# A change to a kernel

A Trainium2 kernel in Tile for eight cores. Each change is traced through the code before it is run; then its result is given, and at the end why.

## The inputs

From the reference program:

~~~python
kernel_name = 'mk_flamingo_gated_d1_seqx_r4_e62d9c'
~~~

The reference program's inputs, by name, type and shape, before any split over the cores:

~~~text
x: bfloat16 [32, 128, 256]
ctx_1024: bfloat16 [32, 128, 256]
g_xattn: bfloat16 [1]
g_ffn: bfloat16 [1]
L0_xattn_Wt: bfloat16 [128, 128]
L0_xattn_Wp: bfloat16 [128, 128]
L0_xattn_Wg: bfloat16 [128, 128]
L0_xattn_Wz: bfloat16 [8, 16, 16]
L0_xattn_gamma: bfloat16 [128]
L0_xattn_beta: bfloat16 [128]
L0_ffn_Wq: bfloat16 [512, 256]
L0_ffn_keys: bfloat16 [4, 128, 2, 64]
L0_ffn_down_embed: bfloat16 [4096, 256]
L0_ffn_up_embed: bfloat16 [4096, 256]
L0_ffn_Wg: bfloat16 [1024, 256]
L0_ffn_Wu: bfloat16 [1024, 256]
L0_ffn_Wd: bfloat16 [256, 1024]
~~~

## The kernel

This version passes the check below.

~~~python
import concourse.bass as bass
from concourse import mybir
BF = mybir.dt.bfloat16
F32 = mybir.dt.float32
U32 = mybir.dt.uint32
U16 = mybir.dt.uint16
ALU = mybir.AluOpType
AF = mybir.ActivationFunctionType
AX = mybir.AxisListType
PSUM = bass.MemoryType.PSUM
P = 128
NB = 4
D = 256
NIX = 32
EPS = 1e-5
def input_shard_spec():
    s = (("core_a", "core_b", "hbm"), None, None)
    return {"x": s, "ctx_1024": s}
def kernel(tc, ins, outs):
    nc = tc.nc
    out = outs[0]
    V, S, T, G = nc.vector, nc.scalar, nc.tensor, nc.gpsimd
    RG = [list(range(8))]
    ET = mybir.EngineType
    with tc.tile_pool(name="const", bufs=1) as cp, tc.tile_pool(name="work", bufs=2) as wp:
        xr = ins["x"].rearrange("b c d -> c b d")
        cr = ins["ctx_1024"].rearrange("b c d -> c b d")
        xt = [cp.tile([P, 2, D], BF, name="xt%d" % i) for i in range(2)]
        ct = [cp.tile([P, 2, D], BF, name="ct%d" % i) for i in range(2)]
        wx = cp.tile([P, 3, P], BF, name="wx")
        wz = cp.tile([P, 16], BF, name="wz")
        gam = cp.tile([P, 4], BF, name="gam")
        nc.sync.dma_start(out=xt[0][:], in_=xr[:, 0:2])
        S.dma_start(out=wz[:], in_=ins["L0_xattn_Wz"].rearrange("g o c -> (g o) c"))
        nc.sync.dma_start(out=ct[0][:], in_=cr[:, 0:2])
        S.dma_start(out=wx[:, 0, :], in_=ins["L0_xattn_Wt"][:, :])
        nc.sync.dma_start(out=wx[:, 1, :], in_=ins["L0_xattn_Wp"][:, :])
        S.dma_start(out=wx[:, 2, :], in_=ins["L0_xattn_Wg"][:, :])
        nc.sync.dma_start(out=xt[1][:], in_=xr[:, 2:4])
        nc.sync.dma_start(out=ct[1][:], in_=cr[:, 2:4])
        keysT = cp.tile([P, 512], BF, name="keysT")
        wq = cp.tile([P, 4, D], BF, name="wq")
        for p in range(2):
            nc.sync.dma_start(
                out=wq[p * 64:(p + 1) * 64],
                in_=ins["L0_ffn_Wq"][p * 256:(p + 1) * 256, :].rearrange("(h n) d -> n h d", h=4),
            )
        nc.sync.dma_start_transpose(out=keysT[:], in_=ins["L0_ffn_keys"].rearrange("h k p n -> (h k) (p n)"))
        dnT = [cp.tile([P, 2, 2048], BF, name="dnT%d" % q) for q in range(2)]
        for q in range(2):
            nc.sync.dma_start_transpose(out=dnT[q][:], in_=ins["L0_ffn_down_embed"][q * 2048:(q + 1) * 2048, :])
        wgfT = cp.tile([P, 2, 1024], BF, name="wgfT")
        wufT = cp.tile([P, 2, 1024], BF, name="wufT")
        nc.sync.dma_start_transpose(out=wgfT[:], in_=ins["L0_ffn_Wg"][:, :])
        nc.sync.dma_start_transpose(out=wufT[:], in_=ins["L0_ffn_Wu"][:, :])
        wdT = cp.tile([P, 8, D], BF, name="wdT")
        nc.sync.dma_start_transpose(out=wdT[:], in_=ins["L0_ffn_Wd"][:, :])
        up = cp.tile([P, NIX, D], BF, name="up")
        nc.sync.dma_start(out=up[:], in_=ins["L0_ffn_up_embed"].rearrange("(a p) d -> p a d", p=P))
        mhalf = cp.tile([P, 8], F32, name="mhalf")
        G.memset(mhalf[:], -0.5)
        ones = cp.tile([P, P], BF, name="ones")
        G.memset(ones[:], 1.0)
        spun = cp.tile([P, 256], BF, name="spun")
        V.memset(spun[:], 0.0)
        warm = cp.tile([P, 2], F32, name="warm")
        S.activation(warm[:, 0:1], mhalf[:, 0:1], AF.Silu)
        ident = cp.tile([P, P], BF, name="ident")
        G.affine_select(out=ident[:], in_=ones[:], pattern=[[-1, P]], compare_op=ALU.is_equal, fill=0.0,
                        base=0, channel_multiplier=1)
        gm = cp.tile([P, 8, 16], BF, name="gm")
        G.affine_select(out=gm[:], in_=ones[:].rearrange("p (a b) -> p a b", b=16), pattern=[[-16, 8], [0, 16]],
                        compare_op=ALU.is_ge, fill=0.0, base=0, channel_multiplier=1)
        G.affine_select(out=gm[:], in_=gm[:], pattern=[[16, 8], [0, 16]],
                        compare_op=ALU.is_ge, fill=0.0, base=15, channel_multiplier=-1)
        for c, n in ((2, "g_xattn"), (3, "g_ffn")):
            G.dma_start(out=gam[:, c:c + 1], in_=ins[n].rearrange("(o c) -> o c", o=1).to_broadcast([P, 1]))
        for c, n in ((0, "gamma"), (1, "beta")):
            G.dma_start(out=gam[:, c:c + 1], in_=ins["L0_xattn_" + n].rearrange("(c o) -> c o", o=1))
        gm16 = cp.tile([P, P], F32, name="gm16")
        gth = cp.tile([P, 2], F32, name="gth")
        tgg = cp.tile([P, 2], F32, name="tgg")
        hnc = [cp.tile([P, D], F32, name="hnc%d" % b) for b in range(NB)]
        hnT = [cp.tile([P, 2, 2 * P], BF, name="hnT%d" % i) for i in range(2)]
        AT = cp.tile([P, 2, 1024], BF, name="AT")
        sil = [cp.tile([P, NIX, 2 * P], BF, name="sil%d" % i) for i in range(2)]
        aT = [cp.tile([P, 8, 2 * P], BF, name="aT%d" % i) for i in range(2)]
        mine = [cp.tile([P, D], BF, name="mine%d" % b) for b in range(3)]
        every = [cp.tile([P, 8, D], BF, name="every%d" % b) for b in range(NB)]
        last_m = [cp.tile([P, P], BF, name="last_m%d" % c) for c in range(2)]
        with tc.tile_pool(name="psm", bufs=3, space=PSUM) as pm:
            pw_cm = tc.tile_pool(name="ps1", bufs=1, space=PSUM)
            ps = pw_cm.__enter__()
            wxT = cp.tile([P, 2, P], BF, name="wxT")
            w2T = cp.tile([P, P], BF, name="w2T")
            def fold_pg():
                ptr = pm.tile([P, 2, P], BF, name="mm")
                for i in range(2):
                    T.transpose(ptr[:, i, :], wx[:, 1 + i, :], ident[:])
                S.activation(wxT[:], ptr[:], AF.Copy)
            wzbT = cp.tile([P, P], BF, name="wzbT")
            def fold_z():
                wzbd = cp.tile([P, 8, 16], BF, name="wzbd")
                V.tensor_tensor(out=wzbd[:], in0=gm[:], in1=wz[:].unsqueeze(1).to_broadcast([P, 8, 16]), op=ALU.mult)
                ptr2 = pm.tile([P, P], BF, name="mm")
                T.transpose(ptr2[:], wzbd[:].rearrange("p a b -> p (a b)"), ident[:])
                S.activation(wzbT[:], ptr2[:], AF.Copy)
            def fold_t():
                pw2 = pm.tile([P, P], F32, name="mm")
                T.matmul(pw2[:], lhsT=wx[:, 0, :], rhs=wzbT[:], start=True, stop=True)
                S.activation(w2T[:], pw2[:], AF.Copy)
            class Pair:
                def __init__(self, hf):
                    self.hf, self.x2, self.c2 = hf, xt[hf], ct[hf]
                def new(self, shape, name, dt=F32):
                    t = cp.tile(shape, dt, name="%s_%d" % (name, self.hf))
                    setattr(self, name, t)
                    return t
                def rsqrt(self, name, var):
                    ve = self.new([P, 2], "ve" + name)
                    V.tensor_scalar(ve[:], var, EPS, None, op0=ALU.add)
                    G.tensor_tensor(out=self.new([P, 2], name)[:], in0=ve[:], in1=mhalf[:, :2], op=ALU.pow)
                def x_stats(self):
                    st, mv = self.new([P, 2, 6], "st"), self.new([P, 2, 2], "mv")
                    for i in range(2):
                        V.bn_stats(st[:, i, :], self.x2[:, i, :])
                    for i in range(2):
                        V.bn_aggr(mv[:, i, :], st[:, i, :])
                    self.rsqrt("rs", mv[:, :, 1])
                def x_shift(self):
                    V.scalar_tensor_tensor(out=self.new([P, 2], "nb")[:], in0=self.mv[:, :, 0], scalar=-1.0, in1=self.rs[:],
                                           op0=ALU.mult, op1=ALU.mult)
                def x_norm(self, i):
                    if i == 0:
                        self.new([P, 2, D], "xn", BF)
                    S.activation(self.xn[:, i, :], self.x2[:, i, :], AF.Identity, bias=self.nb[:, i:i + 1], scale=self.rs[:, i:i + 1])
                def p_mm(self):
                    self.pp = ps.tile([P, 2, D], F32, name="pp")
                    T.matmul(self.pp[:], lhsT=wxT[:, 0, :], rhs=self.xn[:], start=True, stop=True)
                def g_mm0(self):
                    self.pg = ps.tile([P, 2, D], F32, name="pg")
                    T.matmul(self.pg[:], lhsT=wxT[:, 1, :], rhs=self.c2[:], start=True, stop=True)
                def g_mm1(self):
                    S.activation(self.new([P, 2, D], "gsb")[:], self.pg[:], AF.Copy)
                def y_mm(self):
                    self.py = ps.tile([P, 2, D], F32, name="py%d" % self.hf)
                    T.matmul(self.py[:], lhsT=w2T[:], rhs=self.c2[:], start=True, stop=True)
                def zt_(self):
                    zt = self.new([P, 2, D], "z")
                    S.activation(zt[:], self.c2[:], AF.Copy, scale=gth[:, 0:1])
                def z_(self):
                    G.tensor_tensor(out=self.z[:], in0=self.z[:], in1=self.x2[:], op=ALU.add)
                def y_stats(self):
                    sp = self.new([P, 2, 3], "sp")
                    sty, mvy = self.new([P, 2, 6], "sty"), self.new([P, 2, 2], "mvy")
                    for i in range(2):
                        V.bn_stats(sty[:, i, :], self.py[:, i, :])
                    for i in range(2):
                        V.bn_aggr(mvy[:, i, :], sty[:, i, :])
                def y_sums(self):
                    sp, mvy = self.sp, self.mvy
                    V.tensor_copy(sp[:, :, 1], mvy[:, :, 0])
                    V.tensor_tensor(out=sp[:, :, 2], in0=mvy[:, :, 0], in1=mvy[:, :, 0], op=ALU.mult)
                    V.tensor_tensor(out=sp[:, :, 2], in0=sp[:, :, 2], in1=mvy[:, :, 1], op=ALU.add)
                def att(self):
                    sp = self.sp
                    for i in range(2):
                        jk = wp.tile([P, D], BF, name="jk")
                        V.scalar_tensor_tensor(out=jk[:], in0=self.pp[:, i, :], scalar=2.0, in1=self.gsb[:, i, :],
                                               op0=ALU.mult, op1=ALU.mult, accum_out=sp[:, i, 0:1])
                def sums(self):
                    self.pgs = pm.tile([P, 2, 3], F32, name="mm")
                    T.matmul(self.pgs[:], lhsT=gm16[:], rhs=self.sp[:], start=True, stop=True)
                def a_var(self):
                    gs, t1, t2 = self.new([P, 2, 3], "gs"), self.new([P, 2], "t1"), self.new([P, 2], "t2")
                    V.tensor_copy(gs[:], self.pgs[:])
                    V.tensor_tensor(out=t1[:], in0=gs[:, :, 1], in1=gs[:, :, 1], op=ALU.mult)
                    V.tensor_tensor(out=t2[:], in0=gs[:, :, 0], in1=gs[:, :, 0], op=ALU.mult)
                    V.tensor_tensor(out=t1[:], in0=gs[:, :, 2], in1=t1[:], op=ALU.subtract)
                    V.tensor_tensor(out=t2[:], in0=t1[:], in1=t2[:], op=ALU.mult)
                    self.rsqrt("rv", t2[:])
                def h_(self):
                    sc = self.new([P, 2], "sc")
                    V.scalar_tensor_tensor(out=sc[:], in0=self.gs[:, :, 0], scalar=tgg[:, 0:1], in1=self.rv[:], op0=ALU.mult, op1=ALU.mult)
                    sth, mvh = self.new([P, 2, 6], "sth"), self.new([P, 2, 2], "mvh")
                    for i in range(2):
                        b = 2 * self.hf + i
                        V.scalar_tensor_tensor(out=hnc[b][:], in0=self.py[:, i, :], scalar=sc[:, i:i + 1], in1=self.z[:, i, :],
                                               op0=ALU.mult, op1=ALU.add)
                    for i in range(2):
                        V.bn_stats(sth[:, i, :], hnc[2 * self.hf + i][:])
                    for i in range(2):
                        V.bn_aggr(mvh[:, i, :], sth[:, i, :])
                    self.rsqrt("rs2", mvh[:, :, 1])
                    cb = self.new([P, 2], "cb")
                    V.tensor_tensor(out=cb[:], in0=sc[:], in1=self.gs[:, :, 1], op=ALU.mult)
                    V.tensor_scalar(cb[:], cb[:], -1.0, tgg[:, 1:2], op0=ALU.mult, op1=ALU.add)
                def h_norm(self):
                    nb2 = self.new([P, 2], "nb2")
                    V.scalar_tensor_tensor(out=nb2[:], in0=self.mvh[:, :, 0], scalar=-1.0, in1=self.rs2[:], op0=ALU.mult, op1=ALU.mult)
                    hns = []
                    for i in range(2):
                        hn = wp.tile([P, D], BF, name="hn")
                        S.activation(hn[:], hnc[2 * self.hf + i][:], AF.Identity, bias=nb2[:, i:i + 1], scale=self.rs2[:, i:i + 1])
                        hns.append(hn)
                    for i in range(2):
                        hn = hns[i]
                        pt = pm.tile([P, 2, P], BF, name="mm")
                        for k in range(2):
                            T.transpose(pt[:, k, :], hn[:, k * P:(k + 1) * P], ident[:])
                        S.activation(hnT[self.hf][:, :, i * P:(i + 1) * P], pt[:], AF.Copy)
                def h_shift(self):
                    for i in range(2):
                        b = 2 * self.hf + i
                        G.tensor_scalar(hnc[b][:], hnc[b][:], self.cb[:, i:i + 1], None, op0=ALU.add)
            def fold_keys():
                for dc in range(2):
                    for p in range(2):
                        pa = pm.tile([P, 512], F32, name="mm")
                        for h in range(4):
                            T.matmul(pa[:, h * P:(h + 1) * P], lhsT=wq[p * 64:(p + 1) * 64, h, dc * P:(dc + 1) * P],
                                     rhs=keysT[p * 64:(p + 1) * 64, h * P:(h + 1) * P], start=True, stop=True)
                        S.activation(AT[:, dc, p * 512:(p + 1) * 512], pa[:], AF.Copy)
            sims = {}
            def score(b):
                if b == 0:
                    halves = [ps.tile([P, 512], F32, name=n) for n in ("pg", "pp")]
                    keep = [h[:].rearrange("p (h k) -> p h k", k=P) for h in halves]
                else:
                    sim = cp.tile([P, 8, P], F32, name="sim%d" % b)
                    keep = [sim[:, 0:4, :], sim[:, 4:8, :]]
                for hf in range(2):
                    pS = halves[hf] if b == 0 else pm.tile([P, 512], F32, name="mm")
                    for k in range(2):
                        T.matmul(pS[:], lhsT=hnT[b // 2][:, k, (b % 2) * P:(b % 2 + 1) * P],
                                 rhs=AT[:, k, hf * 512:(hf + 1) * 512], start=(k == 0), stop=(k == 1))
                    if b:
                        S.activation(keep[hf], pS[:], AF.Copy)
                sims[b] = keep
            def down(pr, u0, u1):
                for u in range(u0, u1):
                    pw = pm.tile([P, 2, 256], F32, name="mm")
                    for i in range(2):
                        ix = 2 * u + i
                        for k in range(2):
                            T.matmul(pw[:, i], lhsT=dnT[ix // 16][:, k, (ix % 16) * P:(ix % 16 + 1) * P], rhs=hnT[pr][:, k, :],
                                     start=(k == 0), stop=(k == 1))
                    S.activation(sil[pr][:, 2 * u:2 * u + 2, :], pw[:], AF.Silu)
            def mlp(pr, u0, u1):
                for u in range(u0, u1):
                    ev = []
                    for w, f, n in ((wgfT, AF.Silu, "sg"), (wufT, AF.Copy, "su")):
                        pw = pm.tile([P, 2, 256], F32, name="mm")
                        for i in range(2):
                            c = 2 * u + i
                            for k in range(2):
                                T.matmul(pw[:, i], lhsT=w[:, k, c * P:(c + 1) * P], rhs=hnT[pr][:, k, :],
                                         start=(k == 0), stop=(k == 1))
                        e = wp.tile([P, 2, 256], BF, name=n, bufs=4)
                        S.activation(e[:], pw[:], f)
                        ev.append(e)
                    gated.append((pr, u, ev))
            gated = []
            def gate(n, E):
                for pr, u, ev in gated[:n]:
                    E.tensor_tensor(out=aT[pr][:, 2 * u:2 * u + 2, :], in0=ev[0][:], in1=ev[1][:], op=ALU.mult)
                del gated[:n]
            iota = cp.tile([P, P], BF, name="iota")
            iota8 = cp.tile([P, 8, 8, 8], BF, name="iota8")
            st_ = {}
            def pick_a(b):
                sim = sims.pop(b)
                m8 = wp.tile([P, 8, 8], F32, name="m8")
                mi = wp.tile([P, 8, 8], U32, name="mi")
                for i in range(9):
                    if i < 8:
                        V.max(out=m8[:, i, :], in_=sim[i // 4][:, i % 4, :])
                        yield
                    if i > 0:
                        V.max_index(out=mi[:, i - 1, :], in_max=m8[:, i - 1, :], in_values=sim[(i - 1) // 4][:, (i - 1) % 4, :])
                        yield
                cand = wp.tile([P, 4, 8, 8], F32, name="cand")
                V.tensor_tensor(out=cand[:], in0=m8[:, 0:4, :].unsqueeze(3).to_broadcast([P, 4, 8, 8]),
                                in1=m8[:, 4:8, :].unsqueeze(2).to_broadcast([P, 4, 8, 8]), op=ALU.add)
                yield
                mib = wp.tile([P, 8, 8], BF, name="mib")
                V.tensor_copy(mib[:], mi[:])
                yield
                s8 = wp.tile([P, 4, 8], F32, name="s8")
                pk = wp.tile([P, 4, 8], U16, name="pk")
                for h in range(5):
                    if h < 4:
                        V.max(out=s8[:, h, :], in_=cand[:, h].rearrange("p a b -> p (a b)"))
                        yield
                    if h > 0:
                        V.max_index(out=pk[:, h - 1, :], in_max=s8[:, h - 1, :], in_values=cand[:, h - 1].rearrange("p a b -> p (a b)"))
                        yield
                dd = wp.tile([P, 4, 8], F32, name="dd")
                V.tensor_tensor(out=dd[:], in0=s8[:], in1=s8[:, :, 0:1].to_broadcast([P, 4, 8]), op=ALU.subtract)
                yield
                ab = wp.tile([P, 2, 32, 2], U16, name="ab")
                pk2 = pk[:].rearrange("p h k -> p (h k)").unsqueeze(2).to_broadcast([P, 32, 2])
                V.tensor_scalar(ab[:, 0], pk2, 3, None, op0=ALU.logical_shift_right)
                yield
                V.tensor_scalar(ab[:, 1], pk2, 7, None, op0=ALU.bitwise_and)
                yield
                eq = wp.tile([P, 8, 8, 8], BF, name="eq")
                st_[b] = (dd, eq, mib, ab)
                V.tensor_tensor(out=eq[:].rearrange("p s k (a t) -> p (s k) a t", t=2),
                                in0=iota8[:].rearrange("p s k (a t) -> p (s k) a t", t=2),
                                in1=ab[:].rearrange("p s k t -> p (s k) t").unsqueeze(2).to_broadcast([P, 64, 4, 2]), op=ALU.is_equal)
                yield
            def pick_t(b):
                th = wp.tile([P, 4, 8], F32, name="th")
                S.activation(th[:], st_[b][0][:], AF.Tanh, scale=0.5)
                st_[b] += (th,)
            hot = {}
            def pick_b(b):
                dd, eq, mib, ab, th = st_.pop(b)
                V.tensor_tensor(out=eq[:], in0=eq[:], in1=mib[:].unsqueeze(2).to_broadcast([P, 8, 8, 8]), op=ALU.mult)
                yield
                idx = wp.tile([P, 8, 8], BF, name="idx")
                with nc.allow_low_precision("sum of one nonzero small integer"):
                    V.tensor_reduce(out=idx[:], in_=eq[:], axis=AX.X, op=ALU.add)
                yield
                dn = wp.tile([P, 4, 8], F32, name="dn")
                V.tensor_scalar(dn[:], th[:], -1.0, 1.0, op0=ALU.mult, op1=ALU.add)
                yield
                cl = wp.tile([P, 4, 8], BF, name="cl")
                V.tensor_scalar(cl[:], idx[:, 0:4], 31.5, 127.0, op0=ALU.is_ge, op1=ALU.mult)
                yield
                V.reciprocal(dn[:], dn[:])
                yield
                pack = wp.tile([P, 3, 4, 8], BF, name="pack")
                V.tensor_scalar(pack[:, 0], idx[:, 0:4], 31.0, None, op0=ALU.min)
                yield
                ee = wp.tile([P, 4, 8], F32, name="ee")
                V.scalar_tensor_tensor(out=ee[:], in0=th[:], scalar=1.0, in1=dn[:], op0=ALU.add, op1=ALU.mult)
                yield
                V.tensor_tensor(out=pack[:, 1], in0=idx[:, 4:8], in1=cl[:], op=ALU.max)
                yield
                zs = wp.tile([P, 4], F32, name="zs")
                V.tensor_reduce(out=zs[:], in_=ee[:], axis=AX.X, op=ALU.add)
                yield
                V.reciprocal(zs[:], zs[:])
                yield
                V.tensor_tensor(out=pack[:, 2], in0=ee[:], in1=zs[:].unsqueeze(2).to_broadcast([P, 4, 8]), op=ALU.mult)
                yield
                pT = wp.tile([P, 3, 32], BF, name="pT")
                V.transpose(out=pT[:].rearrange("p a b -> p (a b)"), in_=pack[:].rearrange("p a b c -> p (a b c)"))
                yield
                T2 = wp.tile([P, 3, 32, 2], BF, name="T2")
                V.tensor_copy(T2[:], pT[:].unsqueeze(3).to_broadcast([P, 3, 32, 2]))
                yield
                oA = wp.tile([P, 32, 32], BF, name="oA")
                oB = wp.tile([P, 32, P], BF, name="oB")
                hot[b] = (oA, oB)
                def pairs(ap):
                    return ap.rearrange("p g (a t) -> p g a t", t=2)
                def iot(n):
                    return iota[:, 0:n].rearrange("p (a t) -> p a t", t=2).unsqueeze(1).to_broadcast([P, 32, n // 2, 2])
                def row(r, n):
                    return T2[:, r].unsqueeze(2).to_broadcast([P, 32, n // 2, 2])
                V.tensor_tensor(out=pairs(oA[:]), in0=iot(32), in1=row(0, 32), op=ALU.is_equal)
                yield
                E = G if b < 3 else V
                E.tensor_tensor(out=pairs(oA[:]), in0=pairs(oA[:]), in1=row(2, 32), op=ALU.mult)
                V.tensor_tensor(out=pairs(oB[:]), in0=iot(P), in1=row(1, P), op=ALU.is_equal)
                yield
            def steps(gen, n=99):
                for _ in range(n):
                    if next(gen, 0) == 0:
                        return
            def zipped(u, v):
                live = [u, v]
                while live:
                    for g in list(live):
                        if next(g, 0) == 0:
                            live.remove(g)
            def spin(n):
                junk = ps.tile([P, 256], F32, name="junk")
                for _ in range(n):
                    T.matmul(junk[:], lhsT=ident[:], rhs=spun[:], start=True, stop=True)
            H0, H1 = Pair(0), Pair(1)
            with tc.manual_schedule(engines={ET.PE, ET.Activation, ET.DVE, ET.Pool}):
                H0.x_stats()
                spin(8)
                fold_pg()
                fold_z()
                V.tensor_scalar(gm16[:], gm[:].rearrange("p a b -> p (a b)"), 1.0 / 16.0, None, op0=ALU.mult)
                H0.x_shift()
                H1.x_stats()
                H0.g_mm0()
                H0.x_norm(0)
                fold_t()
                spin(2)
                H0.y_mm()
                H0.x_norm(1)
                H0.p_mm()
                H0.y_stats()
                H0.y_sums()
                H0.g_mm1()
                H1.x_shift()
                S.activation(gth[:], gam[:, 2:4], AF.Tanh)
                spin(11)
                H0.att()
                H0.sums()
                H0.zt_()
                H0.z_()
                V.tensor_scalar(tgg[:], gam[:, 0:2], gth[:, 0:1], None, op0=ALU.mult)
                H1.g_mm0()
                H1.y_mm()
                H1.g_mm1()
                spin(6)
                H1.x_norm(0)
                H1.x_norm(1)
                H1.p_mm()
                H0.a_var()
                H1.zt_()
                fold_keys()
                spin(12)
                H1.y_stats()
                H1.z_()
                H0.h_()
                H1.y_sums()
                H1.att()
                H1.sums()
                H0.h_norm()
                H1.a_var()
                score(0)
                score(1)
                a0 = pick_a(0)
                down(0, 0, 4)
                H1.h_()
                steps(a0, 5)
                H1.h_norm()
                G.iota(iota8[:], pattern=[[0, 8], [0, 8], [1, 8]], base=0, channel_multiplier=0, allow_small_or_imprecise_dtypes=True)
                G.iota(iota[:], pattern=[[1, P]], base=0, channel_multiplier=0, allow_small_or_imprecise_dtypes=True)
                H0.h_shift()
                H1.h_shift()
                for e in every:
                    G.tensor_copy(e[:, 0, 0:1], hnc[3][:, 0:1])
                steps(a0)
            pw_cm.__exit__(None, None, None)
            with tc.tile_pool(name="psG", bufs=1, space=PSUM) as pG, tc.tile_pool(name="pso", bufs=1, space=PSUM) as pso, \
                    tc.collective(replica_groups=RG, shared_outs=[e[:] for e in every], sems=5) as cc:
                gXs = {}
                def spread(b, q):
                    oA, oB = hot[b]
                    if q == 0:
                        gXs[b] = wp.tile([P, NIX, P], BF, name="gX")
                    gX = gXs[b]
                    pg4 = pG.tile([P, 4, 16, 32], F32, name="pg4")
                    for g in range(16):
                        for j in range(4):
                            T.matmul(pg4[:, j, g, :], lhsT=oB[32 * j:32 * j + 32, 16 * q + g, :],
                                     rhs=oA[32 * j:32 * j + 32, 16 * q + g, :], start=True, stop=True,
                                     tile_position=(32 * j, 0))
                    for j in range(4):
                        t0 = 32 * j + 16 * q
                        S.activation(gX[:, :, t0:t0 + 16].rearrange("p x g -> p g x"), pg4[:, j], AF.Copy)
                def weigh(b, E, c0=0, c1=4):
                    gX = gXs[b]
                    for c in range(c0, c1):
                        cs = slice(8 * c, 8 * c + 8)
                        E.tensor_tensor(out=gX[:, cs, :], in0=gX[:, cs, :], in1=sil[b // 2][:, cs, (b % 2) * P:(b % 2 + 1) * P],
                                        op=ALU.mult)
                def send(src, dst, sem):
                    inc = cc.remote_dma_broadcast_einops(dst, src, remote_sem=sem, repeat="R p f -> S p R f")
                    cc.wait_inc(sem, inc, acquire=[dst])
                def store(b):
                    nc.sync.dma_start(out=out.rearrange("(r b) c d -> b c r d", r=8)[b], in_=every[b][:])
                pos = {}
                def fin_mm(b, lo, hi):
                    if lo == 0:
                        pos[b] = pm.tile([P, D], F32, name="mm") if b == 1 else pso.tile([P, D], F32, name="po")
                    ts = slice((b % 2) * P, (b % 2 + 1) * P)
                    for n in range(lo, hi):
                        l, r = (aT[b // 2][:, n, ts], wdT[:, n, :]) if n < 8 else (gXs[b][:, n - 8, :], up[:, n - 8, :])
                        T.matmul(pos[b][:], lhsT=l, rhs=r, start=(n == 0), stop=(n == 39))
                def fin_out(b):
                    V.scalar_tensor_tensor(out=mine[b][:], in0=pos[b][:], scalar=gth[:, 1:2], in1=hnc[b][:],
                                           op0=ALU.mult, op1=ALU.add)
                    send(mine[b][:], every[b][:], cc.sems[b])
                    store(b)
                def spread_last(b, q):
                    oA, oB = hot[b]
                    if q == 0:
                        gXs[b] = wp.tile([P, NIX, P], BF, name="gX")
                    gX = gXs[b]
                    xs = slice(16 * q, 16 * q + 16)
                    t0 = (b % 2) * P
                    pg4 = pG.tile([P, 4, 32, 16], F32, name="pg4")
                    for g in range(32):
                        for j in range(4):
                            T.matmul(pg4[:, j, g, :], lhsT=oB[32 * j:32 * j + 32, g, :], rhs=oA[32 * j:32 * j + 32, g, xs],
                                     start=True, stop=True, tile_position=(32 * j, 0))
                    wt = sil[b // 2][:, :, t0:t0 + P]
                    xa, xv = slice(16 * q, 16 * q + 8), slice(16 * q + 8, 16 * q + 16)
                    g4 = pg4[:].rearrange("p j g x -> p (j g) x")
                    S.activation(gX[:, xa, :].rearrange("p x t -> p t x"), g4[:, :, 0:8], AF.Copy)
                    V.tensor_tensor(out=gX[:, xv, :].rearrange("p x t -> p t x"), in0=g4[:, :, 8:16],
                                    in1=wt[:, xv, :].rearrange("p x t -> p t x"), op=ALU.mult)
                    V.tensor_tensor(out=gX[:, xa, :], in0=gX[:, xa, :], in1=wt[:, xa, :], op=ALU.mult)
                dcs = [slice(c * P, (c + 1) * P) for c in range(2)]
                def fin_last_mlp(b):
                    pos[b] = [pm.tile([P, P], F32, name="mm") for _ in range(2)]
                    for c in range(2):
                        for i in range(8):
                            T.matmul(pos[b][c][:], lhsT=aT[b // 2][:, i, (b % 2) * P:(b % 2 + 1) * P], rhs=wdT[:, i, dcs[c]],
                                     start=(i == 0), stop=False)
                def fin_last_up(b, x0, x1, c):
                    for ix in range(x0, x1):
                        T.matmul(pos[b][c][:], lhsT=gXs[b][:, ix, :], rhs=up[:, ix, dcs[c]], start=False, stop=(ix == NIX - 1))
                def fin_last_out(b):
                    for c in range(2):
                        V.scalar_tensor_tensor(out=last_m[c][:], in0=pos[b][c][:], scalar=gth[:, 1:2], in1=hnc[b][:, dcs[c]],
                                               op0=ALU.mult, op1=ALU.add)
                        send(last_m[c][:], every[b][:, :, dcs[c]], cc.sems[3 + c])
                    store(b)
                with tc.manual_schedule(engines={ET.PE, ET.Activation, ET.DVE, ET.Pool}):
                    down(0, 4, 8)
                    pick_t(0)
                    down(0, 8, 16)
                    score(2)
                    score(3)
                    zipped(pick_b(0), pick_a(1))
                    mlp(0, 0, 4)
                    gate(4, G)
                    pick_t(1)
                    spread(0, 0)
                    down(1, 0, 2)
                    spread(0, 1)
                    weigh(0, G, 0, 2)
                    down(1, 2, 10)
                    zipped(pick_b(1), pick_a(2))
                    weigh(0, G, 2, 4)
                    pick_t(2)
                    spread(1, 0)
                    down(1, 10, 12)
                    spread(1, 1)
                    weigh(1, G, 0, 2)
                    down(1, 12, 16)
                    mlp(1, 0, 4)
                    fin_mm(0, 0, 24)
                    zipped(pick_b(2), pick_a(3))
                    weigh(1, G, 2, 4)
                    pick_t(3)
                    spread(2, 0)
                    fin_mm(0, 24, 40)
                    spread(2, 1)
                    weigh(2, G, 2, 4)
                    fin_mm(1, 0, 40)
                    b3 = pick_b(3)
                    steps(b3, 1)
                    gate(1, V)
                    gate(1, V)
                    steps(b3, 3)
                    gate(1, V)
                    steps(b3, 3)
                    gate(1, V)
                    steps(b3, 3)
                    fin_out(0)
                    steps(b3, 1)
                    weigh(2, V, 0, 1)
                    steps(b3, 1)
                    weigh(2, V, 1, 2)
                    steps(b3, 2)
                    fin_out(1)
                    steps(b3)
                    fin_mm(2, 0, 32)
                    spread_last(3, 0)
                    fin_mm(2, 32, 40)
                    fin_last_mlp(3)
                    spread_last(3, 1)
                    fin_out(2)
                    fin_last_up(3, 0, 16, 0)
                    fin_last_up(3, 0, 16, 1)
                    fin_last_up(3, 16, 32, 0)
                    fin_last_up(3, 16, 32, 1)
                    fin_last_out(3)
~~~

## The check

Each version is built for the chip and then run in the instruction-level simulator with its race detector on. The run must end, and the outputs must be finite and agree with the reference within bounds. A version can fail by a data race, a semaphore race, a deadlock, NaN or inf, wrong values, a read of memory that it has not written, or a refusal by the build. The simulator fills memory that was never written with NaN and refuses most reads of bytes that still belong to an earlier tile. Tile gives a tile its slot at its first write; tiles of one tag take their slots in the order in which the code first writes them, while other ready work may be reordered; a deadlock over slots is found when the kernel is built. The race detector takes semaphore waits and drains, with what follows from them, as order. Queue order serves between TensorE's matmuls and transposes, except in the row-tile case below; on another engine it does not order a compute instruction's write after an earlier compute instruction's read, whatever the distance. It also counts as data races, when nothing orders them, two engines on one PSUM bank and 32-partition quadrant, reads included; two matmuls from different row tiles of one tiling mode into one bank and quadrant; and two Pool instructions in which different Q7 cores both read or both write the same 16 partitions, the cores being counted from each operand's start partition. A wait on an engine's compute instruction covers its earlier compute instructions. Most reads of SBUF or PSUM bytes last written under another tensor's name are refused, padding included.

## Change 1, to the kernel above

~~~diff
--- before.py
+++ after.py
@@ -23,6 +23,8 @@
     RG = [list(range(8))]
     ET = mybir.EngineType
     with tc.tile_pool(name="const", bufs=1) as cp, tc.tile_pool(name="work", bufs=2) as wp:
+        hp_cm = tc.tile_pool(name="head", bufs=1)
+        hp = hp_cm.__enter__()
         xr = ins["x"].rearrange("b c d -> c b d")
         cr = ins["ctx_1024"].rearrange("b c d -> c b d")
         xt = [cp.tile([P, 2, D], BF, name="xt%d" % i) for i in range(2)]
@@ -113,7 +115,7 @@
                 def __init__(self, hf):
                     self.hf, self.x2, self.c2 = hf, xt[hf], ct[hf]
                 def new(self, shape, name, dt=F32):
-                    t = cp.tile(shape, dt, name="%s_%d" % (name, self.hf))
+                    t = hp.tile(shape, dt, name="%s_%d" % (name, self.hf))
                     setattr(self, name, t)
                     return t
                 def rsqrt(self, name, var):
@@ -363,7 +365,7 @@
                     return T2[:, r].unsqueeze(2).to_broadcast([P, 32, n // 2, 2])
                 V.tensor_tensor(out=pairs(oA[:]), in0=iot(32), in1=row(0, 32), op=ALU.is_equal)
                 yield
-                E = G if b < 3 else V
+                E = G if b == 0 else V
                 E.tensor_tensor(out=pairs(oA[:]), in0=pairs(oA[:]), in1=row(2, 32), op=ALU.mult)
                 V.tensor_tensor(out=pairs(oB[:]), in0=iot(P), in1=row(1, P), op=ALU.is_equal)
                 yield
@@ -442,13 +444,14 @@
                     G.tensor_copy(e[:, 0, 0:1], hnc[3][:, 0:1])
                 steps(a0)
             pw_cm.__exit__(None, None, None)
-            with tc.tile_pool(name="psG", bufs=1, space=PSUM) as pG, tc.tile_pool(name="pso", bufs=1, space=PSUM) as pso, \
+            hp_cm.__exit__(None, None, None)
+            with tc.tile_pool(name="gx", bufs=3) as gp, tc.tile_pool(name="psG", bufs=1, space=PSUM) as pG, tc.tile_pool(name="pso", bufs=1, space=PSUM) as pso, \
                     tc.collective(replica_groups=RG, shared_outs=[e[:] for e in every], sems=5) as cc:
                 gXs = {}
                 def spread(b, q):
                     oA, oB = hot[b]
                     if q == 0:
-                        gXs[b] = wp.tile([P, NIX, P], BF, name="gX")
+                        gXs[b] = gp.tile([P, NIX, P], BF, name="gX")
                     gX = gXs[b]
                     pg4 = pG.tile([P, 4, 16, 32], F32, name="pg4")
                     for g in range(16):
@@ -486,7 +489,7 @@
                 def spread_last(b, q):
                     oA, oB = hot[b]
                     if q == 0:
-                        gXs[b] = wp.tile([P, NIX, P], BF, name="gX")
+                        gXs[b] = gp.tile([P, NIX, P], BF, name="gX")
                     gX = gXs[b]
                     xs = slice(16 * q, 16 * q + 16)
                     t0 = (b % 2) * P
@@ -532,25 +535,25 @@
                     down(1, 0, 2)
                     spread(0, 1)
                     weigh(0, G, 0, 2)
-                    down(1, 2, 10)
+                    down(1, 2, 9)
                     zipped(pick_b(1), pick_a(2))
                     weigh(0, G, 2, 4)
                     pick_t(2)
                     spread(1, 0)
-                    down(1, 10, 12)
+                    down(1, 9, 12)
                     spread(1, 1)
                     weigh(1, G, 0, 2)
                     down(1, 12, 16)
                     mlp(1, 0, 4)
-                    fin_mm(0, 0, 24)
                     zipped(pick_b(2), pick_a(3))
                     weigh(1, G, 2, 4)
+                    spread(2, 0)
                     pick_t(3)
-                    spread(2, 0)
-                    fin_mm(0, 24, 40)
+                    fin_mm(0, 0, 16)
                     spread(2, 1)
+                    fin_mm(0, 16, 40)
                     weigh(2, G, 2, 4)
-                    fin_mm(1, 0, 40)
+                    fin_mm(1, 0, 36)
                     b3 = pick_b(3)
                     steps(b3, 1)
                     gate(1, V)
@@ -559,23 +562,22 @@
                     gate(1, V)
                     steps(b3, 3)
                     gate(1, V)
-                    steps(b3, 3)
-                    fin_out(0)
-                    steps(b3, 1)
+                    steps(b3, 4)
                     weigh(2, V, 0, 1)
                     steps(b3, 1)
                     weigh(2, V, 1, 2)
-                    steps(b3, 2)
+                    steps(b3)
+                    fin_out(0)
+                    spread_last(3, 0)
+                    fin_mm(1, 36, 40)
                     fin_out(1)
-                    steps(b3)
-                    fin_mm(2, 0, 32)
-                    spread_last(3, 0)
-                    fin_mm(2, 32, 40)
+                    fin_mm(2, 0, 24)
+                    spread_last(3, 1)
+                    fin_mm(2, 24, 40)
                     fin_last_mlp(3)
-                    spread_last(3, 1)
-                    fin_out(2)
                     fin_last_up(3, 0, 16, 0)
                     fin_last_up(3, 0, 16, 1)
                     fin_last_up(3, 16, 32, 0)
+                    fin_out(2)
                     fin_last_up(3, 16, 32, 1)
                     fin_last_out(3)
~~~

### Trace

1. The hunks in order.
 - A pool `hp` ("head", SBUF, bufs=1) is entered after `wp`.
 - `Pair.new` allocates from `hp` instead of `cp`.
 - The `oA` weight multiply goes to V for b=1 and b=2.
 - `hp` is exited after `ps1`, and a pool `gp` ("gx", bufs=3) is opened.
 - `gX` moves from `wp` (2 slots) to `gp` (3 slots), in `spread` and `spread_last`.
 - `down(1, ...)` is split at 9 instead of 10.
 - `spread(2, 0)` moves ahead of `pick_t(3)`, and `fin_mm(0)` is split 0-16 and 16-40 around `spread(2, 1)`.
 - `fin_mm(1)` is split 0-36 and 36-40 around `spread_last(3, 0)`.
 - The b3 steps, `fin_out(0..2)`, `fin_mm(2)` and `spread_last(3, q)` are reordered.

2. Is any Pair tile used after `hp_cm.__exit__`? The Pair methods all run in the first manual schedule, ending with `H1.h_shift()`, which reads `self.cb`. The second section reads `hnc`, `hnT`, `gth`, `sil`, `aT`, `sim1..3` and `every`, all allocated with `cp.tile`. `pick_a`, `pick_b` and `pick_t` use `wp`, `iota` and `iota8`. `a0` is exhausted before the exit and touches no Pair tile. No late reader exists.

3. Who orders the first `gX` write against the head tiles under it? Tile releases a tile only after all its accessors and makes the next holder of the bytes wait. The late head reads, such as Pool's `h_shift` reading `cb`, are traced before the first `spread(0, 0)` ACT write, so a wait on them points backwards. The order is supplied and forms no cycle.

4. Is the pool closing well nested? SBUF pools open as const, work, head; head is the top one when it closes, and gx takes its place. `psm` is opened after head and remains open, but it is PSUM, another memory. Nothing printed makes the two memories share one stack; the builder's own bookkeeping is not printed.

5. Space. `gX` is 32*128*2 = 8 KiB per partition. The work pool loses 16 KiB and gx takes 24 KiB. Each Pair holds `xn` 1 KiB, `gsb` 2 KiB, `z` 2 KiB, so two hold 10 KiB plus small tiles, all leaving `cp`. The tail peak changes by 24 - 16 - 10 or more, that is, down by at least 2 KiB. The head peak drops by 16 KiB. No growth.

6. Is all of `gX` written under its own name before reading? `spread` q=0 writes t0 = 0, 32, 64, 96 (16 columns each, all 32 x); q=1 writes 16, 48, 80, 112. Together these make 128 columns. `weigh(0, G, 0, 2)` follows `spread(0, 1)`; `weigh(2, G, 2, 4)` follows `spread(2, 1)`. For b=3, q=0 writes x 0-15 and q=1 x 16-31; the first reader, `fin_last_up`, follows both. Covered.

7. `gX` slots. b=0, 1, 2 take three slots. `spread(2, 0)` now precedes every `fin_mm(0)` read, which two slots could not bear, but slot three is free. b=3 is first written in `spread_last(3, 0)` by ACT. At that place gX1 still has its readers `fin_mm(1, 36, 40)` ahead, gX2 still `fin_mm(2)`, and gX0 is finished by `fin_mm(0, 16, 40)`, traced earlier on PE. Gx3 therefore gets slot 0 and waits only backwards, with no deadlock.

8. The split accumulation of `fin_mm(0)`: `start=(n == 0)` on `po`, n=0..15, then 64 `spread(2, 1)` matmuls with start=True, then n=16..39. The PSUM page of the Trainium skill says a first matmul clears written-bits across its whole bank in its quadrants. `pg4` is 4*16*32*4 = 8 KiB, four banks; `po` takes one and "mm" three: eight in all. No clear reaches `po`. Likewise `pos[1]` lies in an "mm" bank while `spread_last(3, 0)` writes `pg4`, and `po` for b=2 (n=0..23, then 24..39) is open while `spread_last(3, 1)` writes `pg4`. The sums survive.

9. Slots of "po" and "mm". `fin_mm(2, 0, 24)` first writes `po`, one slot, whose holder `pos[0]` is last read in `fin_out(0)`; that is traced before. `pos[1]` holds one "mm" slot up to `fin_out(1)`; no other "mm" tile is first written between. `fin_last_mlp` then takes two slots, whose previous holders are all read earlier. `pg4` has one slot: each spread's ACT or V readers are traced before the next spread. Every wait points backwards.

10. Cross-engine cycle in manual order? DVE now runs `steps(b3)`, `fin_out(0)`, the V parts of `spread_last(3, 0)`, `fin_out(1)`, the V parts of `spread_last(3, 1)`, `fin_out(2)`, `fin_last_out`. `fin_out(1)` needs PE n=36..39, traced before it. `fin_out(2)` follows `fin_mm(2, 24, 40)`. Every tile dependency goes from earlier text to later text, and each engine follows the text, so no cycle forms.

11. Data readiness. `fin_mm(2)` and `fin_last_mlp` read `aT[1]`: four `gate(1, V)` calls empty the four entries of `mlp(1, 0, 4)`; the first four left by `gate(4, G)`. `weigh(2, ...)` covers chunks 2-3 on G and 0, 1 on V, before `fin_mm(2)`. `hot[3]` is set once `steps(b3)` exhausts the generator, before `spread_last(3, 0)`. `pick_t(3)` adds `th` before `pick_b(3)` pops. `down(1, ...)` still covers 0..15: 0-2, 2-9, 9-12, 12-16.

12. The multiply on V: `oA` and `T2` are bf16 SBUF tiles from partition 0, so the two inputs share a start quadrant. The VectorE page of the Trainium skill warns that a same-engine read after write needs a semaphore; the `is_equal` write of `oA` precedes directly, and Tile tracks that dependency and emits the wait. Output equals in0 exactly, element by element. `spread` then waits on V. Pool loses two instructions, adding no core overlap.

13. `oA`/`oB` slots (2): b=2 reuses b=0's, read by `spread(0, 1)`; b=3 reuses b=1's, read by `spread(1, 1)`; both are traced before their writers. `th` b=3 reuses b=1's, read in `pick_b(1)`.

14. Sends: each `fin_out(b)` keeps `cc.sems[b]`, and the last uses sems 3 and 4, once each; all cores run the same order 0, 1, 2, 3. `every[b]` writes and stores are unchanged in number. No increment is shared anew.

15. Weighing. No fault was found. The riskiest new access is the ACT write of gX3 into gX0's slot, closed by `fin_mm(0, 16, 40)` preceding it; next is the reuse of head bytes by gx, closed by Tile's releases. A residue stays with pool nesting while `psm` is open. The forecast is that the version passes.

Verdict before the run: it passes the check (chance of passing: 85 in 100).

### Result

The version passed the check.

## Why change 1 passed

A near version deadlocked:

~~~text
concourse.bass_interp.DeadlockException: Deadlock detected!
Tile gX_1328 (needed by I-1394, InstActivation from kernel.py::461) is waiting for a slot of tag 'gX' (without tag= or offset=, a tile's tag is its name) of pool 'work' (bufs=2); all of that tag's slots are held by gX_1022, gX_758.
Tile pg4_1417 (needed by I-1418, InstMatmult from kernel.py::456) is waiting for a slot of tag 'pg4' (without tag= or offset=, a tile's tag is its name) of pool 'psG' (bufs=1); all of that tag's slots are held by pg4_1329.
If the tiles on a line above must be live at the same time, raise bufs= for their tag or give some of them another tag.
[cut]
~~~

From that version to this one:

~~~diff
--- before.py
+++ after.py
@@ -24,4 +24,6 @@
     ET = mybir.EngineType
     with tc.tile_pool(name="const", bufs=1) as cp, tc.tile_pool(name="work", bufs=2) as wp:
+        hp_cm = tc.tile_pool(name="head", bufs=1)
+        hp = hp_cm.__enter__()
         xr = ins["x"].rearrange("b c d -> c b d")
         cr = ins["ctx_1024"].rearrange("b c d -> c b d")
@@ -114,5 +116,5 @@
                     self.hf, self.x2, self.c2 = hf, xt[hf], ct[hf]
                 def new(self, shape, name, dt=F32):
-                    t = cp.tile(shape, dt, name="%s_%d" % (name, self.hf))
+                    t = hp.tile(shape, dt, name="%s_%d" % (name, self.hf))
                     setattr(self, name, t)
                     return t
@@ -443,5 +445,6 @@
                 steps(a0)
             pw_cm.__exit__(None, None, None)
-            with tc.tile_pool(name="psG", bufs=1, space=PSUM) as pG, tc.tile_pool(name="pso", bufs=1, space=PSUM) as pso, \
+            hp_cm.__exit__(None, None, None)
+            with tc.tile_pool(name="gx", bufs=3) as gp, tc.tile_pool(name="psG", bufs=1, space=PSUM) as pG, tc.tile_pool(name="pso", bufs=1, space=PSUM) as pso, \
                     tc.collective(replica_groups=RG, shared_outs=[e[:] for e in every], sems=5) as cc:
                 gXs = {}
@@ -449,5 +452,5 @@
                     oA, oB = hot[b]
                     if q == 0:
-                        gXs[b] = wp.tile([P, NIX, P], BF, name="gX")
+                        gXs[b] = gp.tile([P, NIX, P], BF, name="gX")
                     gX = gXs[b]
                     pg4 = pG.tile([P, 4, 16, 32], F32, name="pg4")
@@ -487,5 +490,5 @@
                     oA, oB = hot[b]
                     if q == 0:
-                        gXs[b] = wp.tile([P, NIX, P], BF, name="gX")
+                        gXs[b] = gp.tile([P, NIX, P], BF, name="gX")
                     gX = gXs[b]
                     xs = slice(16 * q, 16 * q + 16)
~~~

The place most easily broken is `spread(2, 0)`, now ahead of all of `fin_mm(0)`. Its ACT copies first write the third `gX`, while gX[0] is unread by `fin_mm(0, 0, 16)` and `fin_mm(0, 16, 40)` and gX[1] by `fin_mm(1, ...)`. `tc.tile_pool(name="gx", bufs=3) as gp` and `gp.tile([P, NIX, P], BF, name="gX")` give it a slot at once.

The near version kept `wp.tile(...)` under `bufs=2`. The message gives both halves: gX_1328 (needed by an InstActivation) waits for a slot held by gX_1022 and gX_758, and pg4_1417 (needed by an InstMatmult) waits for pg4_1329. By the hunk headers, lines 456 and 461 of the near version lie in `spread`, so gX_758 is b=0, gX_1022 b=1, gX_1328 b=2, and the two pg4 tiles are those of `spread(2, 0)` and `spread(2, 1)`.

The cycle: ACT cannot empty pg4_1329 before gX[0] is released; the last gX[0] reads are in `fin_mm(0, 16, 40)`; on PE these follow the `spread(2, 1)` matmuls, which need the single `pg4` slot. Text order on the engines comes from `tc.manual_schedule`; the slot rule is in the message.

The starting kernel lived with two slots because `fin_mm(0, 24, 40)` came before `spread(2, 1)`.

On a chip. No chip run of this version is shown, and a pass in the simulator leaves that open.

The trace in hindsight. Step 7 decided it: slot three is free for b=2. Its reason is too broad, though. "precedes every `fin_mm(0)` read, which two slots could not bear": preceding the reads is not what deadlocks. The starting kernel also put `spread(2, 0)` before `fin_mm(0, 24, 40)` with two slots; the fatal placing is `fin_mm(0, 16, 40)` behind `spread(2, 1)` with one `pg4` slot, a link that step 7 never draws. Step 15 then ranks the gX3 write as riskiest; the gX2 write is the one the near run shows failing.

Step 12: "precedes directly" is false for b=1 and b=2: `zipped` puts a `pick_a` instruction between the two `oA` writes. Tile's dependency holds anyway.

Step 6 is wrong that `fin_last_up` is the first reader of gX for b=3: `V.tensor_tensor(out=gX[:, xa, :], in0=gX[:, xa, :], ...)` in `spread_last(3, 0)` reads it before `spread_last(3, 1)` is reached. That read is still covered, since the ACT copy above it in `spread_last` has written all of `gX[:, xa, :]`.

The pass settles step 4's doubt about closing `hp` while `psm` is open.

To carry over. When a tile's first write is moved ahead of the last reads of an older tile of its tag, check whether those reads sit, on their own engine, behind work that needs another slot which the waiting writer must free; here `gX` and the single `pg4` slot.
